# A change to a kernel

A Trainium2 kernel in raw Bass. Each change is traced through the code before it is run; then its result is given, and at the end why.

## The inputs

The reference program's inputs, by name, type and shape:

~~~text
L0_attn_x: float32 [4, 2048, 512]
L0_attn_input_weights: float32 [512, 512]
L0_attn_xis: float32 [512]
L0_attn_proj_matrix: float32 [512, 512]
L0_ffn_router_w: float32 [512, 64]
L0_ffn_gate_w: float32 [64, 512, 256]
L0_ffn_up_w: float32 [64, 512, 256]
L0_ffn_down_w: float32 [64, 256, 512]
L0_ffn_shared_gate_w: float32 [512, 256]
L0_ffn_shared_up_w: float32 [512, 256]
L0_ffn_shared_down_w: float32 [256, 512]
~~~

## The kernel

This version passes the check below. Parts that the changes do not touch are left out, as marked.

~~~python
from contextlib import ExitStack
import concourse.bass as bass
from concourse import mybir
ALU = mybir.AluOpType
ACT = mybir.ActivationFunctionType
F32 = mybir.dt.float32
F32R = mybir.dt.float32r
BF16 = mybir.dt.bfloat16
I32 = mybir.dt.int32
U32 = mybir.dt.uint32
AX_X = mybir.AxisListType.X
P = 128
H = 512
HB = H // P
TOKENS = 8192
GROUP = 512
J = GROUP // P
GROUPS = TOKENS // GROUP
# ... lines 19 to 24 left out
CB = CAP // P
I = 256
IB = I // P
SCALE = 2.5
EPS = 1e-5
# ... lines 30 to 35 stand in the diff
BLOCKS = TOKENS // P
CHUNK = 4
CHUNKS = E // CHUNK
E_COLS = [slice(48, 48 + CAP), slice(32, 32 + CAP)]
class Turn:
    def __init__(self, i, b, odd=0):
        self.i, self.b, self.odd = i, b, odd
        self.n = 2 * i + b
        self.q = 2 * odd + b
    def next(self):
        return Turn(self.i, 1, self.odd) if self.b == 0 else Turn(self.i + 1, 0, 1 - self.odd)
    def prev(self):
        return Turn(self.i, 0, self.odd) if self.b == 1 else Turn(self.i - 1, 1, 1 - self.odd)
def turn(n):
    return Turn(n // 2, n % 2, n // 2 % 2)
def four(i, k):
    return Turn(i + k // 2, k % 2, 1 - k // 2)
def at_least(eng, sem, value):
    if not (isinstance(value, int) and value <= 0):
        eng.wait_ge(sem, value)
def build(nc, x, iw, xis, proj, router_w, gate_w, up_w, down_w, sgate_w, sup_w, sdown_w, out):
    with ExitStack() as ctx:
        def sb(name, shape, dt=F32):
            return ctx.enter_context(nc.sbuf_tensor(name, shape, dt))
        def ps(name, shape):
            return ctx.enter_context(nc.psum_tensor(name, shape, F32))
        def sem(name):
            return ctx.enter_context(nc.semaphore(name))
        rows = nc.dram_tensor("rows", [TOKENS + SPARE, ROW], F32).ap()
# ... lines 65 to 74 left out
        xt_hi = [sb(f"xt_hi{b}", [P, HB, GROUP], F32R) for b in range(2)]
        xt_lo = [sb(f"xt_lo{b}", [P, HB, GROUP], F32R) for b in range(2)]
        feat_hi = sb("feat_hi", [P, HB, GROUP], F32R)
# ... lines 78 to 80 left out
        ident = sb("ident", [P, P])
# ... lines 82 to 98 left out
        xbuf = [sb(f"xbuf{b}", [P, J, H]) for b in range(2)]
        xn = sb("xn", [P, J, H + 1])
# ... lines 101 to 115 left out
        gate_t = sb("gate_t", [P, GROUP])
        gate_a = sb("gate_a", [P, GROUP])
        hid = sb("hid", [P, GROUP])
        shid_hi = hid_hi[:].rearrange("p a b c -> p (a b c)").rearrange("p (i t) -> p i t", i=IB)
        shid_lo = hid_lo[:].rearrange("p a b c -> p (a b c)").rearrange("p (i t) -> p i t", i=IB)
        outs = [sb(f"outs{b}", [P, 2, H]) for b in range(2)]
# ... lines 122 to 140 left out
        slot_token = sb("slot_token", [P, CHUNK, CB])
        slot_spare = sb("slot_spare", [P, CHUNK, CB])
        raw = [sb(f"raw{b}", [P, GU + DN]) for b in range(2)]
# ... lines 144 to 149 stand in the diff
        shared_first = outs[1][:, 0, :].rearrange("p (m i) -> p m i", m=2)
        router_first = outs[1][:, 1, 0:E]
        zeros = outs[0][:].rearrange("p a h -> p (a h)")[:, 0:ROW]
        xe = [xbuf[b][:].rearrange("p j h -> p (j h)")[:, 0:CB * ROW].rearrange("p (c h) -> p c h", c=CB)
# ... lines 154 to 156 left out
        egu_raw = [raw[b][:, 0:GU].rearrange("p (a q i) -> p a i q", q=P, i=IB) for b in range(2)]
        edn_hi = [sdn_hi[:, :], feat_hi[:, 0:IB, :].rearrange("p a b -> p (a b)")]
        edn_lo = [sdn_lo[:, :], feat_lo[:, 0:IB, :].rearrange("p a b -> p (a b)")]
# ... lines 160 to 171 left out
        pads_made = sem("pads_made")
        proj_copied = sem("proj_copied")
# ... lines 174 to 178 left out
        proj_loaded = [sem(f"proj_loaded{half}") for half in range(2)]
        iw_loaded = [sem(f"iw_loaded{half}") for half in range(2)]
# ... lines 181 to 195 left out
        shared_lo_made = sem("shared_lo_made")
        vec_step = sem("vec_step")
        x_loaded = [sem(f"x_loaded{b}") for b in range(2)]
        moments_made = sem("moments_made")
# ... lines 200 to 205 stand in the diff
        xt_hi_made = sem("xt_hi_made")
        xt_lo_made = sem("xt_lo_made")
        dot_done = sem("dot_done")
# ... lines 209 to 212 left out
        up_done = sem("up_done")
# ... lines 214 to 253 left out
        e_hid_lo_made = sem("e_hid_lo_made")
        down_done = sem("down_done")
        e_out_made = sem("e_out_made")
# ... lines 257 to 262 stand in the diff
        chunks_own = counts_d[:, 1:, :].rearrange("(n c) b t -> n b c t", c=CHUNK)
        chunks_prev = counts_d.rearrange("(n c) b t -> n b c t", c=CHUNK)
        block = ctx.enter_context(nc.Block())
        @block.sync
# ... lines 267 to 282 stand in the diff
            def load_shared_down(b):
                sp.dma_start(raw[b][:, GU:].rearrange("p (c h) -> p c h", c=IB),
                             sdown_w.rearrange("(c p) h -> p c h", p=P)).then_inc(dn_loaded[b], 16)
# ... lines 286 to 291 stand in the diff
            def store_counts(g):
                sp.wait_ge(counts_made, g.n + 1)
                for j in range(2):
                    sp.dma_start(counts_groups[g.n, j], counts[g.b][j * E:(j + 1) * E]).then_inc(
                        counts_stored[g.b], 16)
            def load_chunk(n):
                at_least(sp, past_made, n)
                sp.dma_start(counts_own[:], chunks_own[n]).then_inc(chunk_loaded, 16)
                sp.dma_start(counts_prev[:], chunks_prev[n]).then_inc(chunk_loaded, 16)
            def load_residual(g):
                for a in range(2):
                    at_least(sp, out_stored[a], 16 * g.n)
                    sp.dma_start(outs[a][:], x_halves[g.n, a]).then_inc(residual_loaded[a], 16)
# ... lines 305 to 320 stand in the diff
                for half in range(2):
                    at = slice(half * (H // 2 + 1), (H // 2 + 1, H)[half])
                    sp.dma_start(place[:, :, at], source.rearrange("(c p) d -> p c d", p=P)[:, :, at]).then_inc(
                        loaded[half], 16)
            load_x(turn(0))
# ... lines 326 to 329 left out
            for m, source in enumerate((sgate_w, sup_w)):
                sp.dma_start(shared_first[:, m], source[0:1, :].to_broadcast([P, I])).then_inc(
# ... lines 332 to 335 left out
            for c in range(SPARE // P):
                at = slice(TOKENS + c * P, TOKENS + (c + 1) * P)
                sp.dma_start(rows[at, :], zeros).then_inc(table_made, 16)
                sp.dma_start(out[at, :], zeros[:, 0:H]).then_inc(table_made, 16)
# ... lines 340 to 362 stand in the diff
            load_chunk(0)
            load_chunk(1)
            store_out(turn(GROUPS - 1), 0)
            sp.wait_ge(egu_lo_made, 1)
            load_gate_up(0, gate_w[2], up_w[2])
            load_chunk(2)
            store_out(turn(GROUPS - 1), 1)
            def refill(e):
# ... lines 371 to 373 left out
                load_gate_up(b, gate_w[e.n], up_w[e.n])
                sp.wait_ge(edn_hi_made, e.n - 1)
                sp.wait_ge(edn_lo_made, e.n - 1)
                load_down(b, down_w[e.n])
            sp.wait_ge(edn_lo_made, 1)
            load_down(0, down_w[2])
            refill(turn(3))
            with sp.Fori(0, CHUNKS - 3) as m:
                for k in range(CHUNK):
                    refill(Turn(2 * m + 2 + k // 2, k % 2, k // 2))
# ... lines 384 to 387 left out
        @block.scalar
        def _(act):
            copy = ACT.Copy
            def features(s, r, hi, scale=None):
                act.wait_ge(dot_done, HB * s + r + 1)
                at_least(act, feat_lo_made, HB * s + r - 1)
                act.activation(feat[:, r % 2], pmm[r % 2], ACT.Exp, scale=ab[:, r:r + 1]).then_inc(exp_done, 1)
                act.wait_ge(exp_done, HB * s + r + 1)
                if scale is None:
                    act.activation(hi[:, r, :], feat[:, r % 2], copy).then_inc(feat_hi_made, 1)
                else:
                    act.activation(hi[:, r, :], feat[:, r % 2], copy, scale=scale).then_inc(feat_hi_made, 1)
            def hidden(g, i):
                act.wait_ge(gate_done, IB * g.n + i + 1)
                at_least(act, hid_made, IB * g.n + i)
                act.activation(gate_t[:], pmm[0], ACT.Tanh, scale=0.5).then_inc(tanh_done, 1)
            def hidden_hi(g, i):
                act.wait_ge(hid_made, IB * g.n + i + 1)
                act.activation(shid_hi[:, i, :], hid[:], copy).then_inc(hid_hi_made, 1)
            def copy_logits(g):
                act.wait_ge(logits_t_done, g.n + 1)
                at_least(act, chosen_made, g.n)
                act.activation(logits_t, plog[:], copy).then_inc(logits_t_made, 1)
            def exp_logits(g):
                act.wait_ge(logits_done, g.n + 1)
                act.activation(expn[:].rearrange("p j e -> p (j e)"), plog[:, 0:J * E], ACT.Exp,
                               scale=-1.0).then_inc(expn_made, 1)
# ... lines 415 to 420 stand in the diff
                    for e in range(2):
                        for c in range(CB):
                            at = plook[q][:, e, c, 0:P - 1]
# ... lines 424 to 437 stand in the diff
                    sum_signs(0)
                else:
                    copy_logits(nxt)
                    exp_logits(nxt)
                hidden(g, 1)
                hidden_hi(g, 1)
                if last:
                    sum_signs(1)
            act.wait_ge(ab_made, 1)
            act.activation(ab2[:], ab[:], ACT.Exp, scale=2.0).then_inc(ab2_exp, 1)
            def square_sum(r):
                ins = act.activation(square[:] if r % 2 == 0 else gate_t[:], iw_raw[:, r, 0:H], ACT.Square,
# ... lines 450 to 455 left out
            for half in range(2):
                hi_half(1, half, xt_hi[1], (pout2, ptr)[half])
            for half in range(2):
                act.wait_ge(iw_loaded[half], 16)
# ... lines 460 to 462 left out
            act.activation(less_row[:], ppos[0:6, :], copy).then_inc(less_row_made, 1)
            act.wait_ge(iw_sums_turned, 1)
            act.activation(iw_row[:], ppos[0:6, :], copy).then_inc(iw_row_made, 1)
            act.wait_ge(router_less_made, 1)
            act.activation(router[:, :, 0:E], router_raw, copy).then_inc(router_hi_made, 1)
            act.wait_ge(ab2_made, 1)
            features(0, 0, wt_hi, scale=ab2[:, 0:1])
            features(0, 1, wt_hi, scale=ab2[:, 1:2])
            features(0, 2, wt_hi, scale=ab2[:, 2:3])
            for half in range(2):
                hi_half(2, half, xt_hi[0], (pout2, ptr)[half])
            act.wait_ge(shared_less_made, 1)
            act.activation(sgu_hi[:], raw[0][:, 0:GU], copy).then_inc(shared_hi_made, 1)
            features(0, 3, wt_hi, scale=ab2[:, 3:4])
            copy_logits(turn(0))
# ... lines 478 to 484 stand in the diff
                    group(Turn(i, b))
            group(turn(GROUPS - 2))
            group(turn(GROUPS - 1), last=True)
            def gate_up_hi(e):
                act.wait_ge(gu_loaded[e.b], 32 * (e.i + 1))
                act.activation(egu_hi[e.b].rearrange("p (a i q) -> p a i q", i=IB, q=P), egu_raw[e.b],
                               copy).then_inc(egu_hi_made, 1)
            def down_hi(e):
                act.wait_ge(dn_loaded[e.b], 16 * (e.i + (2 if e.b == 0 else 1)))
                act.activation(edn_hi[e.b], raw[e.b][:, GU:], copy).then_inc(edn_hi_made, 1)
            def e_turned_hi(e):
                act.wait_ge(e_turned, e.n + 1)
                act.activation(xt_hi[e.b][:, :, E_COLS[e.b]], ptr_e, copy).then_inc(e_xt_hi_made, 1)
            def e_silu(e):
                act.wait_ge(e_gate_done, e.n + 1)
                at_least(act, e_hid_made, e.n)
                act.activation(gate_t[:], pmm[0], ACT.Silu).then_inc(silu_done, 1)
            def e_hidden_hi(e):
                act.wait_ge(e_hid_made, e.n + 1)
                act.activation(hid_hi[:, e.b].rearrange("p a b -> p (a b)"), hid[:], copy).then_inc(
                    e_hid_hi_made, 1)
            def e_out(e):
                act.wait_ge(slot_w_made, e.n + 1)
                at_least(act, added, 16 * CB * (e.n - 1))
                for c in range(CB):
                    act.wait_ge(down_done, CB * e.n + c + 1)
                    act.activation(outs[e.b][:, c], pout[c], copy, scale=slot_w[e.q][:, c:c + 1]).then_inc(
# ... lines 512 to 526 left out
            act.wait_ge(up_done, IB * GROUPS)
# ... lines 528 to 530 left out
            for b in range(2):
                act.wait_ge(out_stored[b], 16 * GROUPS)
# ... lines 533 to 540 left out
        @block.vector
        def _(dve):
            steps = [0]
            def step(ins, base=0, apart=False):
                ins.then_inc(vec_step, 1)
                steps[0] += 1
                dve.wait_ge(vec_step, base + steps[0])
                if apart:
                    dve.memset(wait_carrier[:], 0.0)
            def split(values, rounded, three, lo, made):
                step(dve.tensor_copy(rounded[:], values[:]))
                at = three[:].rearrange("p c t k -> p t c k")
                for k in range(3):
                    if k != lo:
                        dve.tensor_copy(at[:, :, :, k], rounded[:].bitcast(F32))
                dve.tensor_tensor(at[:, :, :, lo], values[:], rounded[:].bitcast(F32), ALU.subtract).then_inc(made, 1)
            def less_first(dst, source, first):
                return dve.tensor_tensor(dst, source, first, ALU.subtract)
            def lo_half(n, half, hi, lo, psum=ptr):
                dve.wait_ge(xt_hi_made, 2 * n + half + 1)
# ... lines 561 to 566 stand in the diff
                    ins = dve.tensor_tensor(lo[:, r, :], feat[:, r % 2], hi[:, r, :].bitcast(F32), ALU.subtract)
                else:
                    ins = dve.scalar_tensor_tensor(out=lo[:, r, :], in0=feat[:, r % 2], scalar=scale,
                                                   in1=hi[:, r, :].bitcast(F32), op0=ALU.mult,
# ... lines 571 to 577 stand in the diff
            def deviations(g, base):
                dve.wait_ge(moments_made, g.n + 1)
                dve.memset(wait_carrier[:], 0.0)
                for j in range(J):
                    ins = dve.bn_aggr(mean_var[:, j, :], stats[:, j, :])
                step(ins, base)
                step(dve.tensor_scalar(var_eps[:], mean_var[:, :, 1], EPS, None, ALU.add), base)
                step(dve.tensor_scalar(rstd2[:].bitcast(I32), var_eps[:].bitcast(I32), 1, None,
                                       ALU.arith_shift_right), base)
                step(dve.tensor_scalar(rstd[:].bitcast(I32), rstd2[:].bitcast(I32), -1.0,
                                       float(RSQRT_SEED), ALU.mult, ALU.add), base)
                for _ in range(3):
                    step(dve.tensor_tensor(rstd2[:], rstd[:], rstd[:], ALU.mult), base)
                    step(dve.scalar_tensor_tensor(out=rstd2[:], in0=rstd2[:], scalar=-0.5, in1=var_eps[:],
                                                  op0=ALU.mult, op1=ALU.mult), base)
# ... lines 593 to 600 stand in the diff
                ins.then_inc(xn_made, 1)
                step(dve.tensor_tensor(rstd2[:], rstd[:], rstd[:], ALU.mult), base)
                dve.scalar_tensor_tensor(out=xn[:, :, H], in0=mean_var[:, :, 1], scalar=float(H),
                                         in1=rstd2[:], op0=ALU.mult, op1=ALU.mult).then_inc(norm_made, 1)
# ... lines 605 to 655 left out
            def slot_tokens(n):
                for q in range(2):
                    dve.wait_ge(signs_summed, 2 * n + q + 1)
                    at = slice(2 * q, 2 * q + 2)
                    dve.scalar_tensor_tensor(out=slot_token[:, at, :], in0=sign_sum[:, at, :], scalar=0.5,
# ... lines 661 to 663 left out
                dve.scalar_tensor_tensor(out=slot_spare[:], in0=slot_token[:], scalar=float(TOKENS),
# ... lines 665 to 669 left out
            def hidden(g, i, base):
                dve.wait_ge(tanh_done, IB * g.n + i + 1)
                step(dve.scalar_tensor_tensor(out=gate_a[:], in0=gate_t[:], scalar=1.0, in1=pmm[0],
                                              op0=ALU.add, op1=ALU.mult), base)
                dve.wait_ge(up_done, IB * g.n + i + 1)
                at_least(dve, hid_hi_made, IB * g.n + i)
                dve.scalar_tensor_tensor(out=hid[:], in0=gate_a[:], scalar=0.5, in1=pmm[1],
                                         op0=ALU.mult, op1=ALU.mult).then_inc(hid_made, 1)
            def hidden_lo(g, i):
                dve.wait_ge(hid_hi_made, IB * g.n + i + 1)
                dve.tensor_tensor(shid_lo[:, i, :], hid[:], shid_hi[:, i, :].bitcast(F32),
                                  ALU.subtract).then_inc(hid_lo_made, 1)
# ... lines 682 to 684 left out
                tile = outs[j // 2][:, j % 2, :]
                dve.tensor_tensor(tile, pout[j % 2], tile, ALU.add).then_inc(out_free, 1)
            def group(g, base, before_last=False, last=False):
# ... lines 688 to 709 stand in the diff
                    rank_groups(base)
                hidden(g, 1, base)
                if not last:
                    choose(nxt, base)
                hidden_lo(g, 1)
                if last:
                    slot_tokens(0)
                    pass_blocks(1)
                else:
                    weigh(nxt, base)
                output(g, 0)
                output(g, 1)
                if not last:
                    count(nxt)
                if last:
# ... lines 725 to 731 stand in the diff
                else:
                    output(g, 3)
            def gate_up_lo(e):
                dve.wait_ge(egu_hi_made, e.n + 1)
                dve.tensor_tensor(egu_lo[e.b].rearrange("p (a i q) -> p a i q", i=IB, q=P), egu_raw[e.b],
                                  egu_hi[e.b].bitcast(F32).rearrange("p (a i q) -> p a i q", i=IB, q=P),
                                  ALU.subtract).then_inc(egu_lo_made, 1)
            dve.memset(wait_carrier[:], 0.0).then_inc(out_free, 2)
            dve.memset(iw_raw[:, :, H], 0.0).then_inc(pads_made, 1)
# ... lines 741 to 744 left out
            dve.tensor_copy(xn[:, :, H], less[:, 0])
            dve.wait_ge(ab2_exp, 1)
            dve.tensor_scalar(ab2[:], ab2[:], 1.0 / H, None, ALU.mult).then_inc(ab2_made, 1)
            dve.wait_ge(proj_loaded[0], 16)
            dve.tensor_copy(less[:, 1], xbuf[1][:, :, 0])
            less_first(xn[:, :, 1:H // 2 + 1], xbuf[1][:, :, 1:H // 2 + 1],
                       xbuf[1][:, :, 0:1].to_broadcast([P, HB, H // 2])).then_inc(proj_copied, 1)
            dve.wait_ge(proj_loaded[1], 16)
            less_first(xn[:, :, H // 2 + 1:H], xbuf[1][:, :, H // 2 + 1:H],
                       xbuf[1][:, :, 0:1].to_broadcast([P, HB, H // 2 - 1])).then_inc(proj_copied, 1)
            dve.wait_ge(proj_copied, 2)
            split(less, less_r, less3, 1, less_made)
            for half in range(2):
                lo_half(0, half, proj_hi, proj_lo, (ptr, pmm2)[half])
            for half in range(2):
                lo_half(1, half, xt_hi[1], xt_lo[1], (pout2, ptr)[half])
            for half in range(2):
                dve.wait_ge(iw_loaded[half], 16)
# ... lines 763 to 770 left out
            normalise(turn(0), 0)
# ... lines 772 to 778 left out
            dve.tensor_tensor(router[:, :, E:], router_raw, router[:, :, 0:E].bitcast(F32),
                              ALU.subtract).then_inc(router_made, 1)
            features_lo(0, 2, wt_hi, wt_lo, scale=ab2[:, 2:3])
            for half in range(2):
                lo_half(2, half, xt_hi[0], xt_lo[0], (pout2, ptr)[half])
            features_lo(0, 3, wt_hi, wt_lo, scale=ab2[:, 3:4])
            moments(turn(1))
            deviations(turn(1), 0)
            dve.wait_ge(consts_made, 1)
            scores(turn(0), 0)
            def first_group(g, base):
                nxt = g.next()
                features_lo(1, 0, feat_hi, feat_lo)
                normalise(nxt, base)
                features_lo(1, 1, feat_hi, feat_lo)
                best_in_group(base)
                rank_groups(base)
                features_lo(1, 2, feat_hi, feat_lo)
                features_lo(1, 3, feat_hi, feat_lo)
                lo_half(nxt.n + 2, 0, xt_hi[nxt.b], xt_lo[nxt.b])
# ... lines 799 to 804 stand in the diff
                outputs(g, base)
            start, per_group = steps[0], 29
            steps[0] = 0
            first_group(turn(0), start)
            start += steps[0] - per_group
            steps[0] = 0
            group(turn(1), start + per_group)
            with dve.Fori(1, GROUPS // 2 - 1) as i:
                for b in range(2):
                    steps[0] = 0
# ... lines 815 to 823 stand in the diff
                                  ALU.subtract).then_inc(edn_lo_made, 1)
            def slot_weights(e):
                at_least(dve, e_out_made, CB * (e.n - 3))
                dve.tensor_copy(slot_w[e.q][:].unsqueeze(2), xe[e.b][:, :, bass.ds(H + e.n, 1)]).then_inc(
                    slot_w_made, 1)
            def e_turned_lo(e):
                dve.wait_ge(e_xt_hi_made, e.n + 1)
                slot_weights(e)
                dve.tensor_tensor(xt_lo[e.b][:, :, E_COLS[e.b]], ptr_e, xt_hi[e.b][:, :, E_COLS[e.b]].bitcast(F32),
                                  ALU.subtract).then_inc(e_xt_lo_made, 1)
            def e_hidden(e):
                dve.wait_ge(silu_done, e.n + 1)
                dve.wait_ge(e_up_done, e.n + 1)
                at_least(dve, e_hid_hi_made, e.n)
                at_least(dve, e_hid_lo_made, e.n)
                dve.tensor_tensor(hid[:], gate_t[:], pmm[1], ALU.mult).then_inc(e_hid_made, 1)
            def e_hidden_lo(e):
                dve.wait_ge(e_hid_hi_made, e.n + 1)
                dve.tensor_tensor(hid_lo[:, e.b].rearrange("p a b -> p (a b)"), hid[:],
                                  hid_hi[:, e.b].rearrange("p a b -> p (a b)").bitcast(F32),
                                  ALU.subtract).then_inc(e_hid_lo_made, 1)
            def stage(e, next_rows=True, next_weights=True, look=None):
                if next_rows:
                    e_turned_lo(e.next())
                if next_weights:
                    gate_up_lo(e.next())
# ... lines 850 to 855 left out
            output(turn(GROUPS - 1), 3)
# ... lines 857 to 865 left out
        @block.tensor
        def _(pe):
            def products(psum, pairs, first=True, final=True):
                for n, (lh, ll, rh, rl) in enumerate(pairs):
                    pe.matmul(psum, lh, rh, start=first and n == 0, stop=False)
                    pe.matmul(psum, lh, rl, start=False, stop=False)
                    ins = pe.matmul(psum, ll, rh, start=False, stop=final and n == len(pairs) - 1)
                return ins
            def turn_half(n, src, half, psum=ptr, free=None):
# ... lines 875 to 882 stand in the diff
                    ins = pe.transpose(ppos[0:6, c * P:(c + 1) * P], small[:, c].rearrange("p t k -> p (t k)"),
                                       ident[:])
                return ins
            def projected(r, hi, lo, blocks=range(HB), final=False):
                at = slice(r * P, (r + 1) * P)
                return products(pmm[r % 2], [(proj_hi[:, d, at], proj_lo[:, d, at], hi[:, d, :], lo[:, d, :])
                                             for d in blocks], first=0 in blocks, final=final)
# ... lines 890 to 892 left out
            def dense_dots(g, blocks=range(HB)):
                pe.wait_ge(xt_lo_made, 2 * (g.n + 2) + 2)
                for r in blocks:
                    if r < 2:
                        at_least(pe, hid_made, IB * g.n)
                    pe.wait_ge(exp_done, HB * (g.n + 1) + r - 1)
                    projected(r, xt_hi[g.b], xt_lo[g.b], final=True).then_inc(dot_done, 1)
            def shared_products(g, i, m, blocks=range(HB)):
                if 0 not in blocks:
                    pass
                elif i == 0:
                    pe.wait_ge(exp_done, HB * (g.n + 2) - 1 + m)
                else:
                    pe.wait_ge(hid_made, IB * g.n + 1)
                final = HB - 1 in blocks
                at = [slice(m * HB * I + h * I + i * P, m * HB * I + h * I + (i + 1) * P) for h in range(HB)]
                ins = products(pmm[m], [(sgu_hi[:, at[h]], sgu_lo[:, at[h]], xt_hi[g.b][:, h, :],
                                         xt_lo[g.b][:, h, :]) for h in blocks],
                               first=0 in blocks, final=final)
                if final:
                    ins.then_inc((gate_done, up_done)[m], 1)
            def logits(g):
                pe.wait_ge(xt_lo_made, 2 * (g.n + 2) + 2)
# ... lines 916 to 928 left out
            def count(g):
                pe.wait_ge(earlier_made, J * g.n + J)
                at_least(pe, counts_made, g.n)
                for q in range(2):
                    at = ppos[:, q * P:(q + 1) * P]
                    pe.matmul(at, chosen[:, 2 * q:2 * q + 2, :], upto[:], start=True, stop=False)
                    ins = pe.matmul(at, earlier[g.b][:, 2 * q:2 * q + 2, :], ones[:], start=False, stop=True)
                ins.then_inc(counts_done, 1)
            def look_up(n):
                pe.wait_ge(past_made, n + 1)
                at_least(pe, slot_cols_made, n)
# ... lines 940 to 945 left out
            def attention(g, j):
                at = slice(j * P, (j + 1) * P)
                pe.wait_ge(feat_lo_made, HB * (g.n + 2))
                pe.wait_ge(out_free, J * g.n + j + 1)
                products(pout[j % 2], [(feat_hi[:, r, at], feat_lo[:, r, at], wt_hi[:, r, :], wt_lo[:, r, :])
                                          for r in range(HB)], final=False)
            def shared_down(g, j):
                at = slice(j * P, (j + 1) * P)
                pe.wait_ge(hid_lo_made, IB * (g.n + 1))
                products(pout[j % 2], [(shid_hi[:, i, at], shid_lo[:, i, at], sdn_hi[:, i * H:(i + 1) * H],
                                           sdn_lo[:, i * H:(i + 1) * H]) for i in range(IB)],
                         first=False).then_inc(out_done, 1)
            def output(g, j):
                attention(g, j)
                shared_down(g, j)
            def group(g):
# ... lines 962 to 975 stand in the diff
                shared_products(g, 1, 0, (0, 1))
                fold_logits(nxt)
                shared_products(g, 1, 0, (2, 3))
                shared_products(g, 1, 1)
                attention(g, 0)
                attention(g, 1)
                if first:
                    pe.wait_ge(shared_lo_made, 2)
                shared_down(g, 0)
                shared_down(g, 1)
                count(nxt)
                output(g, 2)
                output(g, 3)
            def last_group(g):
# ... lines 990 to 992 left out
                pe.wait_ge(expn_made, GROUPS)
# ... lines 994 to 1001 left out
                output(g, 2)
                attention(g, 3)
# ... lines 1004 to 1019 stand in the diff
            pe.wait_ge(xt_lo_made, 4)
            projected(0, xt_hi[1], xt_lo[1], (2, 3))
# ... lines 1022 to 1024 left out
            projected(1, xt_hi[1], xt_lo[1])
            pe.wait_ge(iw_row_made, 1)
            for r in range(2):
                iw_correction(r)
            for r in range(2, HB):
# ... lines 1030 to 1037 stand in the diff
            pe.wait_ge(router_made, 1)
            logits(turn(0))
            dense_dots(turn(0), (0,))
            pe.wait_ge(consts_made, 1)
            fold_logits(turn(0))
            group(turn(0))
            group(turn(1))
            with pe.Fori(1, GROUPS // 2 - 1) as i:
                for b in range(2):
                    group(Turn(i, b))
            group(turn(GROUPS - 2))
            last_group(turn(GROUPS - 1))
            def e_turn(e):
                pe.wait_ge(gathered[e.b], 16 * CB * (e.i + 1))
                at_least(pe, e_xt_lo_made, e.n)
                for h in range(HB):
                    for c in range(CB):
                        ins = pe.transpose(ptr_e[:, h, c * P:(c + 1) * P], xe[e.b][:, c, h:H:HB],
                                           ident[:])
                ins.then_inc(e_turned, 1)
            def e_gate_up(e, parts=(0, 1)):
                pe.wait_ge(e_xt_lo_made, e.n + 1)
                pe.wait_ge(egu_lo_made, e.n + 1)
                at_least(pe, e_hid_made, e.n)
                for m in parts:
                    for i in range(IB):
                        at = [slice(m * HB * I + h * I + i * P, m * HB * I + h * I + (i + 1) * P)
# ... lines 1065 to 1069 left out
            def e_down(e):
                pe.wait_ge(e_hid_lo_made, e.n + 1)
                pe.wait_ge(edn_lo_made, e.n + 1)
                for c in range(CB):
                    at_least(pe, e_out_made, CB * (e.n - 1) + c + 1)
                    at = slice(c * P, (c + 1) * P)
                    products(pout[c], [
                        (hid_hi[:, e.b, i, at], hid_lo[:, e.b, i, at], edn_hi[e.b][:, i * H:(i + 1) * H],
                         edn_lo[e.b][:, i * H:(i + 1) * H]) for i in range(IB)]).then_inc(down_done, 1)
# ... lines 1079 to 1083 left out
            pe.wait_ge(out_free, 2 + J * GROUPS)
# ... lines 1085 to 1103 left out
        def _(pool):
            steps = [0]
# ... lines 1106 to 1112 left out
            pool.wait_ge(pool_step, steps[0])
# ... lines 1114 to 1125 left out
            pool.wait_ge(pool_step, steps[0])
# ... lines 1127 to 1136 left out
            pool.wait_ge(pool_step, steps[0])
            step(pool.tensor_scalar(slot_half[:], slot_id[:, 0, :], 0.5, None, ALU.add))
            pool.wait_ge(pool_step, steps[0])
            step(pool.memset(jump[BLOCKS:, :, :], 0.0))
            pool.wait_ge(pool_step, steps[0])
# ... lines 1142 to 1144 left out
            pool.tensor_tensor(sgu_lo[:], raw[0][:, 0:GU], sgu_hi[:].bitcast(F32), ALU.subtract).then_inc(
                shared_lo_made, 1)
            pool.wait_ge(shared_hi_made, 2)
            pool.tensor_tensor(sdn_lo[:], raw[0][:, GU:], sdn_hi[:].bitcast(F32), ALU.subtract).then_inc(
                shared_lo_made, 1)
            pool.wait_ge(table_made, 16 * (1 + 2 * SPARE // P))
            last_row = pool.to_reg(TOKENS + SPARE - 1)
            with pool.Fori(0, GROUPS // 2) as i:
                for b in range(2):
                    g = Turn(i, b)
                    pool.wait_ge(chosen_made, g.n + 1)
                    for j in range(J):
                        at_least(pool, earlier_made, J * g.n + j)
# ... lines 1158 to 1160 left out
            def gather(e):
                for c in range(CB):
                    at = CB * e.n + c
                    pool.indirect_dma_start(
                        out=xe[e.b][:, c, :], out_offset=None, in_=rows,
                        in_offset=bass.IndirectOffsetOnAxis(ap=slot_cols[:, at:at + 1], axis=0),
                        bounds_check=last_row, oob_is_err=True).then_inc(gathered[e.b], 16)
            def add_rows(e):
                at_least(pool, added, 16 * CB * e.n)
                for c in range(CB):
                    at = CB * e.n + c
                    pool.wait_ge(e_out_made, at + 1)
                    pool.indirect_dma_start(
                        out=out, out_offset=bass.IndirectOffsetOnAxis(ap=slot_cols[:, at:at + 1], axis=0),
# ... lines 1175 to 1181 stand in the diff
                    pool.wait_ge(slot_cols_made, n // CHUNK + 1)
                if n >= 2:
                    pool.wait_ge(slot_w_made, n - 1)
                gather(turn(n))
                if n == 3:
                    for b in range(2):
                        pool.wait_ge(out_stored[b], 16 * GROUPS)
# ... lines 1189 to 1196 left out
def kernel(**inputs):
# ... lines 1198 to 1207 left out
    args.append(nc.dram_tensor("out_0_dram", (TOKENS + SPARE, H), _mybir.dt.from_np(_np.dtype("float32")),
# ... lines 1209 to 1212 left out
~~~

## The check

Each version is built for the chip and then run in the instruction-level simulator with its race detector on. The run must end, and the outputs must be finite and agree with the reference within bounds. A version can fail by a data race, a semaphore race, a deadlock, NaN or inf, wrong values, a read of memory that it has not written, or a refusal by the build. The simulator fills memory that was never written with NaN and refuses most reads of bytes that still belong to an earlier tile. The race detector takes semaphore waits and drains, with what follows from them, as order. Queue order serves between TensorE's matmuls and transposes, except in the row-tile case below; on another engine it does not order a compute instruction's write after an earlier compute instruction's read, whatever the distance. It also counts as data races, when nothing orders them, two engines on one PSUM bank and 32-partition quadrant, reads included; two matmuls from different row tiles of one tiling mode into one bank and quadrant; and two Pool instructions in which different Q7 cores both read or both write the same 16 partitions, the cores being counted from each operand's start partition. A wait on an engine's compute instruction covers its earlier compute instructions. Most reads of SBUF or PSUM bytes last written under another tensor's name are refused, padding included.

## Change 1, to the kernel above

~~~diff
--- before.py
+++ after.py
@@ -30,6 +30,7 @@
 RSQRT_SEED = 0x5F3759DF
 SLOTS = E * CAP
 SPARE = CAP
+SQ = 32
 ROW = H + E
 GU = 2 * HB * I
 DN = IB * H
@@ -144,6 +145,9 @@
         slot_cols = sb("slot_cols", [P, E * CB], U32)
         slot_w = [sb(f"slot_w{q}", [P, CB]) for q in range(4)]
         router_raw = gate_a[:, 0:HB * E].rearrange("p (c e) -> p c e", c=HB)
+        quad = raw[1][:, 0:J * H]
+        quad_blocks = quad.rearrange("p (k i c) -> p c k i", i=SQ, c=HB)
+        xt_whole = raw[0][:, 0:HB * GROUP].rearrange("p (c t) -> p c t", c=HB)
         square = hid
         iw_raw = raw[1][:, 0:HB * (H + 1)].rearrange("p (c d) -> p c d", c=HB)
         shared_raw = raw[0][:, 0:GU].rearrange("p (m h i) -> p m h i", m=2, h=HB)
@@ -200,6 +204,8 @@
         xn_made = sem("xn_made")
         norm_made = sem("norm_made")
         xn_stored = sem("xn_stored")
+        quad_loaded = sem("quad_loaded")
+        quad_turned = sem("quad_turned")
         w_made = sem("w_made")
         w_stored = sem("w_stored")
         turned = sem("turned")
@@ -257,6 +263,8 @@
         added = sem("added")
         x_groups = x.rearrange("b s h -> (b s) h").rearrange("(g j p) h -> g p j h", j=J, p=P)
         x_halves = x.rearrange("b s h -> (b s) h").rearrange("(g a j p) h -> g a p j h", a=2, j=2, p=P)
+        x_quads = x.rearrange("b s h -> (b s) h").rearrange("(g q j t) h -> g q t j h", q=P // SQ, j=J, t=SQ)
+        rows_quads = rows[0:TOKENS, :].rearrange("(g q j t) h -> g q t j h", q=P // SQ, j=J, t=SQ)
         rows_groups = rows[0:TOKENS, :].rearrange("(g j p) h -> g p j h", j=J, p=P)
         out_halves = out[0:TOKENS, :].rearrange("(g a j p) h -> g a p j h", a=2, j=2, p=P)
         counts_groups = counts_d[:, 1:, :].rearrange("e (g q j) t -> g j e q t", q=2, j=2)
@@ -267,16 +275,19 @@
         def _(sp):
             def load_x(g):
                 sp.dma_start(xbuf[g.b][:], x_groups[g.n]).then_inc(x_loaded[g.b], 16)
+            def load_x_quads(g):
+                for q in range(P // SQ):
+                    sp.dma_start(xbuf[g.b][q:P:P // SQ], x_quads[g.n, q]).then_inc(x_loaded[g.b], 16)
             def load_gate_up(b, gate, up):
                 sp.dma_start(raw[b][:, 0:GU // 2], gate.rearrange("(p c) i -> p (c i)", p=P)).then_inc(
                     gu_loaded[b], 16)
                 sp.dma_start(raw[b][:, GU // 2:GU], up.rearrange("(p c) i -> p (c i)", p=P)).then_inc(
                     gu_loaded[b], 16)
             def load_shifted(place, source, loaded):
-                full = (HB - 1) * P
-                sp.dma_start(place[:, 0:HB - 1], source[1:1 + full].rearrange("(c p) i -> p c i", p=P)).then_inc(
+                full = (P - 1) * HB
+                sp.dma_start(place[0:P - 1], source[1:1 + full].rearrange("(p c) n -> p c n", c=HB)).then_inc(loaded, 16)
+                sp.dma_start(place[P - 1:P, 0:HB - 1], source[1 + full:].rearrange("(p c) n -> p c n", p=1)).then_inc(
                     loaded, 16)
-                sp.dma_start(place[0:P - 1, HB - 1], source[1 + full:]).then_inc(loaded, 16)
                 sp.dma_start(place[P - 1:P, HB - 1], source[0:1]).then_inc(loaded, 16)
             def load_down(b, down):
                 sp.dma_start(raw[b][:, GU:], down.rearrange("(p c) h -> p (c h)", p=P)).then_inc(dn_loaded[b], 16)
@@ -286,6 +297,16 @@
             def store_xn(g):
                 sp.wait_ge(xn_made, g.n + 1)
                 sp.dma_start(rows_groups[g.n][:, :, 0:H], xn[:, :, 0:H]).then_inc(xn_stored, 16)
+            def load_quad(g):
+                sp.wait_ge(xn_made, g.n + 1)
+                sp.wait_ge(norm_made, g.n + 1)
+                at_least(sp, quad_turned, 2 * (g.n - 2))
+                for b in range(HB):
+                    sp.dma_start(quad[b * SQ:(b + 1) * SQ, :], xn[:, :, 1 + b * P:1 + (b + 1) * P]).then_inc(
+                        quad_loaded, 16)
+            def store_xn_quads(g):
+                for q in range(P // SQ):
+                    sp.dma_start(rows_quads[g.n, q][:, :, 0:H], xn[q:P:P // SQ, :, 0:H]).then_inc(xn_stored, 16)
             def store_w(g):
                 sp.wait_ge(w_made, g.n + 1)
                 sp.dma_start(rows_groups[g.n][:, :, H:ROW], weight[:]).then_inc(w_stored, 16)
@@ -305,16 +326,30 @@
             def store_out(g, a):
                 sp.wait_ge(out_free, 2 + J * g.n + 2 * a + 2)
                 sp.dma_start(out_halves[g.n, a], outs[a][:]).then_inc(out_stored[a], 16)
-            def group(g, load=True, last=False):
+            def group(g, first=False):
+                nxt, later = g.next(), Turn(g.i + 1, g.b)
                 load_residual(g)
-                if load:
-                    load_x(Turn(g.i + 1, g.b))
-                if not last:
-                    store_xn(g.next())
+                load_x_quads(later)
+                if first:
+                    store_xn(nxt)
                 store_out(g, 0)
-                if not last:
-                    store_w(g.next())
-                    store_counts(g.next())
+                store_w(nxt)
+                store_counts(nxt)
+                load_quad(later)
+                store_xn_quads(later)
+                store_out(g, 1)
+            def before_last_group(g):
+                nxt = g.next()
+                load_residual(g)
+                sp.wait_ge(quad_turned, 2 * (GROUPS - 2))
+                load_gate_up(1, gate_w[1], up_w[1])
+                load_down(1, down_w[1])
+                sp.wait_ge(xt_lo_made, 2 * (GROUPS + 2))
+                load_gate_up(0, gate_w[0], up_w[0])
+                load_down(0, down_w[0])
+                store_out(g, 0)
+                store_w(nxt)
+                store_counts(nxt)
                 store_out(g, 1)
             sp.dma_start(xis_row[:], xis.rearrange("(c p) -> c p", p=P)).then_inc(xis_loaded, 16)
             for source, place, loaded in ((proj, xbuf[1], proj_loaded), (iw, iw_raw, iw_loaded)):
@@ -340,23 +375,18 @@
             sp.wait_ge(turned, 2)
             load_x(turn(1))
             sp.wait_ge(iw_sums_turned, 1)
-            load_gate_up(1, gate_w[1], up_w[1])
-            load_down(1, down_w[1])
             store_xn(turn(0))
-            sp.wait_ge(shared_lo_made, 2)
-            load_gate_up(0, gate_w[0], up_w[0])
-            load_down(0, down_w[0])
             sp.wait_ge(table_made, 16 * (1 + 2 * SPARE // P))
             store_w(turn(0))
             store_counts(turn(0))
             sp.wait_ge(shared_less_made, 1)
             sp.wait_ge(router_less_made, 1)
-            group(turn(0))
+            group(turn(0), first=True)
             group(turn(1))
             with sp.Fori(1, GROUPS // 2 - 1) as i:
                 for b in range(2):
                     group(Turn(i, b))
-            group(turn(GROUPS - 2), load=False)
+            before_last_group(turn(GROUPS - 2))
             load_residual(turn(GROUPS - 1))
             for b in range(2):
                 sp.wait_ge(counts_stored[b], 32 * GROUPS // 2)
@@ -415,6 +445,11 @@
             def hi_half(n, half, dst, psum=ptr):
                 act.wait_ge(turned, 2 * n + half + 1)
                 act.activation(dst[:, 2 * half:2 * half + 2, :], psum[:], copy).then_inc(xt_hi_made, 1)
+            def hi_quad(g, half):
+                act.wait_ge(quad_turned, 2 * (g.n - 2) + half + 1)
+                act.wait_ge(up_done, IB * (g.n - 1))
+                at = slice(2 * half, 2 * half + 2)
+                act.activation(xt_hi[g.b][:, at, :], xt_whole[:, at, :], copy).then_inc(xt_hi_made, 1)
             def sum_signs(n):
                 for q in range(2):
                     act.wait_ge(lookup_done, 2 * n + q + 1)
@@ -424,14 +459,20 @@
                             ins = act.activation(at, at, ACT.Sign, scale=-1.0, bias=slot_half[:, c:c + 1],
                                                  accum_out=sign_sum[:, 2 * q + e, c:c + 1])
                     ins.then_inc(signs_summed, 1)
-            def group(g, last=False):
+            def group(g, first=False, last=False):
                 nxt = g.next()
-                for r in range(HB):
-                    features(1 + g.n, r, feat_hi)
-                if not last:
+                features(1 + g.n, 0, feat_hi)
+                features(1 + g.n, 1, feat_hi)
+                if not first and not last:
+                    hi_quad(nxt, 0)
+                features(1 + g.n, 2, feat_hi)
+                if not first and not last:
+                    hi_quad(nxt, 1)
+                features(1 + g.n, 3, feat_hi)
+                if first:
                     hi_half(nxt.n + 2, 0, xt_hi[nxt.b])
                 hidden(g, 0)
-                if not last:
+                if first:
                     hi_half(nxt.n + 2, 1, xt_hi[nxt.b])
                 hidden_hi(g, 0)
                 if last:
@@ -478,7 +519,7 @@
             exp_logits(turn(0))
             act.wait_ge(dn_loaded[0], 16)
             act.activation(sdn_hi[:], raw[0][:, GU:], copy).then_inc(shared_hi_made, 1)
-            group(turn(0))
+            group(turn(0), first=True)
             group(turn(1))
             with act.Fori(1, GROUPS // 2 - 1) as i:
                 for b in range(2):
@@ -561,6 +602,17 @@
                 at = slice(2 * half, 2 * half + 2)
                 dve.tensor_tensor(lo[:, at, :], psum[:], hi[:, at, :].bitcast(F32), ALU.subtract).then_inc(
                     xt_lo_made, 1)
+            def turn_quad(g, half):
+                dve.wait_ge(quad_loaded, 16 * HB * (g.n - 1))
+                at_least(dve, xt_hi_made, 2 * (g.n - 1 + 2) + 2)
+                at = slice(2 * half, 2 * half + 2)
+                dve.transpose(xt_whole[:, at, :].rearrange("p c (k i) -> p c k i", i=SQ),
+                              quad_blocks[:, at]).then_inc(quad_turned, 1)
+            def lo_quad(g, half):
+                dve.wait_ge(xt_hi_made, 2 * (g.n + 2) + half + 1)
+                at = slice(2 * half, 2 * half + 2)
+                dve.tensor_tensor(xt_lo[g.b][:, at, :], xt_whole[:, at, :], xt_hi[g.b][:, at, :].bitcast(F32),
+                                  ALU.subtract).then_inc(xt_lo_made, 1)
             def features_lo(s, r, hi, lo, scale=1.0):
                 dve.wait_ge(feat_hi_made, HB * s + r + 1)
                 if isinstance(scale, float):
@@ -571,7 +623,7 @@
                                                    op1=ALU.subtract)
                 ins.then_inc(feat_lo_made, 1)
             def moments(g):
-                dve.wait_ge(x_loaded[g.b], 16 * (g.i + 1))
+                dve.wait_ge(x_loaded[g.b], 16 + 16 * (P // SQ) * g.i)
                 for j in range(J):
                     ins = dve.bn_stats(stats[:, j, :], xbuf[g.b][:, j, :])
                 ins.then_inc(moments_made, 1)
@@ -593,8 +645,12 @@
                     step(dve.scalar_tensor_tensor(out=rstd[:], in0=rstd2[:], scalar=1.5, in1=rstd[:],
                                                   op0=ALU.add, op1=ALU.mult), base)
             def normalise(g, base):
-                dve.wait_ge(turned, 2 * (g.n + 2))
-                at_least(dve, xn_stored, 16 * g.n)
+                if isinstance(g.n, int) and g.n <= 2:
+                    dve.wait_ge(turned, 2 * (g.n + 2))
+                    at_least(dve, xn_stored, 16 * g.n)
+                else:
+                    dve.wait_ge(quad_loaded, 16 * HB * (g.n - 2))
+                    dve.wait_ge(xn_stored, 32 + 16 * (P // SQ) * (g.n - 2))
                 for j in range(J):
                     ins = dve.tensor_scalar(xn[:, j, 0:H], xbuf[g.b][:, j, :], mean_var[:, j, 0:1],
                                             rstd[:, j:j + 1], ALU.subtract, ALU.mult)
@@ -688,22 +744,24 @@
                 nxt = g.next()
                 features_lo(1 + g.n, 0, feat_hi, feat_lo)
                 if not last:
-                    deviations(nxt, base)
+                    turn_quad(nxt, 0)
+                    turn_quad(nxt, 1)
                 features_lo(1 + g.n, 1, feat_hi, feat_lo)
                 if not last:
-                    normalise(nxt, base)
+                    lo_quad(nxt, 0)
                 features_lo(1 + g.n, 2, feat_hi, feat_lo)
+                if not last:
+                    lo_quad(nxt, 1)
                 features_lo(1 + g.n, 3, feat_hi, feat_lo)
                 if last:
                     pass_blocks(0)
-                else:
-                    lo_half(nxt.n + 2, 0, xt_hi[nxt.b], xt_lo[nxt.b])
-                    lo_half(nxt.n + 2, 1, xt_hi[nxt.b], xt_lo[nxt.b])
+                elif not before_last:
+                    moments(Turn(g.i + 1, g.b))
                 hidden(g, 0, base)
                 hidden_lo(g, 0)
                 outputs(g, base, before_last, last)
             def outputs(g, base, before_last=False, last=False):
-                nxt = g.next()
+                nxt, later = g.next(), Turn(g.i + 1, g.b)
                 if not last:
                     scores(nxt, base)
                     best_in_group(base)
@@ -725,7 +783,8 @@
                     gate_up_lo(turn(0))
                     slot_tokens(1)
                 elif not before_last:
-                    moments(Turn(g.i + 1, g.b))
+                    deviations(later, base)
+                    normalise(later, base)
                 output(g, 2)
                 if last:
                     gate_up_lo(turn(1))
@@ -799,6 +858,7 @@
                 choose(g, base)
                 weigh(g, base)
                 lo_half(nxt.n + 2, 1, xt_hi[nxt.b], xt_lo[nxt.b])
+                moments(Turn(g.i + 1, g.b))
                 hidden(g, 0, base)
                 hidden_lo(g, 0)
                 count(g)
@@ -815,9 +875,11 @@
                     group(Turn(i, b), start + per_group * (2 * i + b))
                     assert steps[0] == per_group, steps
             steps[0] = 0
-            group(turn(GROUPS - 2), start + per_group * (GROUPS - 2), before_last=True)
+            start += per_group * (GROUPS - 2)
+            group(turn(GROUPS - 2), start, before_last=True)
+            start += steps[0]
             steps[0] = 0
-            group(turn(GROUPS - 1), start + per_group * (GROUPS - 1), last=True)
+            group(turn(GROUPS - 1), start, last=True)
             def down_lo(e):
                 dve.wait_ge(edn_hi_made, e.n + 1)
                 dve.tensor_tensor(edn_lo[e.b], raw[e.b][:, GU:], edn_hi[e.b].bitcast(F32),
@@ -875,8 +937,8 @@
                 at_least(pe, xt_lo_made, 2 * n + half if free is None else free)
                 for h in range(2):
                     for j in range(J):
-                        at = 1 + (2 * half + h) * P
-                        ins = pe.transpose(psum[:, h, j * P:(j + 1) * P], src[:, j, at:at + P], ident[:])
+                        block = src[:, j, 1 + 2 * half + h::HB]
+                        ins = pe.transpose(psum[:, h, j * P:(j + 1) * P], block, ident[:])
                 ins.then_inc(turned, 1)
             def turn_six(small):
                 for c in range(HB):
@@ -962,14 +1024,14 @@
                 nxt = g.next()
                 first = isinstance(g.n, int) and g.n == 0
                 dense_dots(g, range(1 if first else 0, HB))
-                pe.wait_ge(xn_made, nxt.n + 1)
-                turn_half(nxt.n + 2, xn, 0)
                 if first:
+                    pe.wait_ge(xn_made, nxt.n + 1)
+                    pe.wait_ge(norm_made, nxt.n + 1)
+                    turn_half(nxt.n + 2, xn, 0)
                     pe.wait_ge(shared_lo_made, 1)
                 shared_products(g, 0, 0)
-                pe.wait_ge(norm_made, nxt.n + 1)
-                turn_half(nxt.n + 2, xn, 1)
                 if first:
+                    turn_half(nxt.n + 2, xn, 1)
                     count(g)
                 shared_products(g, 0, 1)
                 logits(nxt)
@@ -1004,16 +1066,15 @@
             pe.wait_ge(ident_made, 1)
             pe.wait_ge(xis_loaded, 16)
             pe.transpose(ppos[:, 0:HB], xis_row[:], ident[0:HB, 0:HB]).then_inc(xis_turned, 1)
-            pe.wait_ge(proj_copied, 1)
+            pe.wait_ge(proj_copied, 2)
             turn_half(0, xn, 0, free=0)
-            pe.wait_ge(proj_copied, 2)
             turn_half(0, xn, 1, psum=pmm2, free=0)
             pe.wait_ge(less_made, 1)
             turn_six(less3).then_inc(less_turned, 1)
-            pe.wait_ge(iw_loaded[0], 16)
+            for half in range(2):
+                pe.wait_ge(iw_loaded[half], 16)
+            pe.wait_ge(pads_made, 1)
             turn_half(1, iw_raw, 0, psum=pout2, free=0)
-            pe.wait_ge(iw_loaded[1], 16)
-            pe.wait_ge(pads_made, 1)
             turn_half(1, iw_raw, 1, free=1)
             pe.wait_ge(xt_lo_made, 3)
             projected(0, xt_hi[1], xt_lo[1], (0, 1))
@@ -1030,8 +1091,8 @@
                 pe.wait_ge(exp_done, r - 1)
                 if r == HB - 1:
                     pe.wait_ge(xn_made, 1)
+                    pe.wait_ge(norm_made, 1)
                     turn_half(2, xn, 0, psum=pout2, free=3)
-                    pe.wait_ge(norm_made, 1)
                     turn_half(2, xn, 1, free=4)
                 projected(r, xt_hi[1], xt_lo[1])
                 iw_correction(r)
@@ -1175,7 +1236,7 @@
                         in_=outs[e.b][:, c, :], in_offset=None, bounds_check=last_row,
                         oob_is_err=True, compute_op=ALU.add).then_inc(added, 16)
             pool.wait_ge(slot_cols_made, 1)
-            pool.wait_ge(xn_stored, 16 * GROUPS)
+            pool.wait_ge(xn_stored, 32 + 16 * (P // SQ) * (GROUPS - 2))
             pool.wait_ge(w_stored, 16 * GROUPS)
             for n in range(E):
                 if n % CHUNK == 0 and n > 0:
~~~

### Trace

1. The hunks, in diff order.
- Constant `SQ = 32`.
- Views: `quad`/`quad_blocks` over `raw[1]`, `xt_whole` over `raw[0]`.
- Semaphores `quad_loaded`, `quad_turned`.
- DRAM views `x_quads`, `rows_quads`.
- SP: `load_x_quads`; `load_shifted` becomes partition-major; `load_quad`, `store_xn_quads`; `group` reordered; `before_last_group` takes the expert 0 and 1 loads; the early loads and the `shared_lo_made` wait go.
- ACT: `hi_quad`; `hi_half` kept for group 0.
- DVE: `turn_quad`, `lo_quad`, new `moments` and `normalise` waits, reordered `group`, `deviations`/`normalise` moved into `outputs`, `moments` added to `first_group`, new step bases.
- PE: strided transposes, stronger early waits, no `xn` transposes after group 0.
- Pool: final `xn_stored` value.

2. Does the feature order agree everywhere? `src[:, j, 1 + 2 * half + h::HB]` with width 513 gives 128 columns for c=0 (1..509) and for c=3 (4..512). Partition p, block c holds feature 1+4p+c. `load_shifted` puts source row 1+4p+c at the same place: 127 partitions, then 3 blocks of partition 127, then row 0 last. Three DMAs as before. It agrees.

3. Is the quad transpose right? `xbuf[q:P:4]` puts token 128q+32j+t at partition 4t+q. `load_quad` flattens (t, q, j, f) into 32 partitions by 2048, so column 128(4q+j)+f and k=4q+j. With f=4i+c, a 32x32 transpose puts feature 1+128b+4i+c at partition 32b+i, token 32k+t. That is 1+4p+c in natural token order. `quad` and `xt_whole` are 2048 wide, within 3072. The DMA pairs [128,4,128] with [32,2048], equal at 65536 elements; the Trainium skill does not say whether the builder wants equal shapes.

4. Semaphore totals. `quad_loaded` gets 64 for each of groups 2..15; `turn_quad(2)` waits 64, `turn_quad(15)` waits 896. `xn_stored` reaches 32+64*14=928, the Pool value. `quad_turned` ends at 28, the `before_last_group` value. `xt_lo_made` ends at 36, the other value there. These counts close.

5. Can a later DMA fill an earlier wait? `load_quad(3)` needs `quad_turned` 2, so DVE has passed its 64 wait. `store_xn_quads(3)` follows `xn_made` 4, and `normalise(3)` waited for 96 first. No mixture occurs.

6. Does `turn_quad(2)` overwrite `raw[0]` under Pool's `sgu_lo` read? `xt_hi_made` 8 needs `turned` 8, and PE issues that last `turn_half` after `pe.wait_ge(shared_lo_made, 1)`. Ordered. Does `turn_quad(g)` overwrite what `lo_quad(g-1)` reads on the same engine? `features_lo(g, 0)` waits for ACT, which waits for `dot_done`, and `dense_dots(g-1)` waits for that `xt_lo_made`. Ordered as well.

7. Is `xt_hi` still read when `hi_quad` writes? For g=2, `up_done` 2 means both halves of group 0 are finished, with earlier TensorE products included. For g=15 it waits 28, groups 0..13. Closed.

8. Step bases: group 14 lacks `deviations` and `normalise`, and `start += steps[0]` counts what it really issued. The first group is counted likewise. In the loop `deviations(later)` and `normalise(later)` replace the same calls for `nxt`, so 29 holds.

9. Does each wait's producer come early enough? Take the steady state first, g=5. DVE runs `moments(turn 7)` after `features_lo`; SP issues `load_x_quads(turn 7)` near the start of its group 5, after `store_out(4, 1)` and the residual loads, which need only outputs of group 4. DVE has issued those before its group 5. No cycle there.

10. Now the first group, whose SP side is different. Added in `first_group` is `moments(Turn(g.i + 1, g.b))`, which for g=0 is turn 2. Its wait is `dve.wait_ge(x_loaded[g.b], 16 + 16 * (P // SQ) * g.i)`, with i=1: `x_loaded[0]` >= 80. `load_x(turn(0))` gives 16. The other 64 come only from `load_x_quads(later)` in SP's `group(turn(0), first=True)`.

11. What does SP pass before that call? The printed order is `store_xn(turn(0))`, the `table_made` wait, `store_w(turn(0))`, `store_counts(turn(0))`, two setup waits, then the group. `store_counts` begins `sp.wait_ge(counts_made, g.n + 1)`, so it needs `counts_made` >= 1.

12. Who can raise `counts_made` to 1? The body of DVE's `count` is left out. PE's `count` raises `counts_done` and itself waits on `counts_made`; its result is in PSUM (`ppos`), which the PSUM page of the Trainium skill says GpSimd and DMA cannot reach. ACT's printed helpers contain no counts copy. That leaves DVE's `count(g)`. In `first_group` the order is `weigh(g, base)`, `lo_half(...)`, `moments(turn 2)`, `hidden(g, 0)`, `hidden_lo(g, 0)`, `count(g)`. No earlier count of group 0 appears.

13. The circle by hand: DVE stands at `x_loaded[0]` >= 80 with the value 16. SP stands at `counts_made` >= 1 with the value 0. DVE cannot reach `count(turn 0)`, and its queue is in order, so nothing behind the wait runs. SP cannot reach `load_x_quads(turn 2)`. Could `store_w(turn(0))` be the blocker instead? `weigh(g)` precedes `moments`, so SP passes it and stops one line later. In the old code `moments` ran in `outputs`, after `count`, so the same SP order was harmless.

14. Remaining places: `before_last_group` waits for `quad_turned` 28 and `xt_lo_made` 36, both met by DVE early in group 14 with no need of SP's later stores. Early PE waits on `proj_copied` 2, both `iw_loaded` and `norm_made` depend on no later PE work.

15. Weighing: the data layout, counts and reuse of `raw` hold on the printed lines. The unequal DMA shapes and the strided DVE transpose leave a small chance of a build refusal. The fault in steps 10 to 13 needs no special schedule: in group 0 SP and DVE wait on each other. The forecast is a deadlock near the start of the run.

Verdict before the run: it deadlocks (chance of passing: 4 in 100).

### Result

The version deadlocked.

~~~text
DeadlockException: Deadlock detected!
simulate(): machine quiescent with 46 timeline(s) still parked — deadlock:
  core 0 I-1442: parked on SemWait { wait: SyncWait { sync_type: semaphore, id: 131, ant_name: Some("x_loaded0"), wait_mode: sem_ge_imm, wait_value: Some(80), wait_reg: None }, receive_overhead_ns: 7 }
  core 0 I-2874: parked on SemWait { wait: SyncWait { sync_type: semaphore, id: 151, ant_name: Some("hid_made"), wait_mode: sem_ge_imm, wait_value: Some(1), wait_reg: None }, receive_overhead_ns: 29 }
[cut]
~~~

## Trying a fix

Step 13 found this: the `x_loaded0` wait for 80 is `moments(turn 2)` in `first_group`, and the `hid_made` wait for 1 stands behind it, as `hidden(g, 0, base)` follows. The call must come after `count(g)`, which frees SP, and before `outputs`, whose `deviations(later, base)` needs it.

~~~diff
--- before.py
+++ after.py
@@ -859,8 +859,8 @@
                 weigh(g, base)
                 lo_half(nxt.n + 2, 1, xt_hi[nxt.b], xt_lo[nxt.b])
-                moments(Turn(g.i + 1, g.b))
                 hidden(g, 0, base)
                 hidden_lo(g, 0)
                 count(g)
+                moments(Turn(g.i + 1, g.b))
                 outputs(g, base)
             start, per_group = steps[0], 29
~~~

With `count(g)` first, `counts_made` reaches 1, SP passes `store_counts(turn(0))` and `load_x_quads` brings `x_loaded0` to 80. `moments` still precedes `deviations` of turn 2, and no printed step count changes. The new risk is small. Most doubt lies in what the deadlock hid: the 32x32 transposes, the reshaping DMAs and the reuse of `raw` had not run. Their printed counts and orders close, so a pass is likelier than not. Chance of passing: 77 in 100.

The patched version passed the check.

The run confirms that with `moments` after `count(g)` the kernel ends and agrees with the reference; the patched version was not run on a chip. The patch cures the fault and gives up only the early place of turn 2's moments in group 0. "must come after `count(g)`" is too strong: SP's first load of turn 2 could instead go ahead of `store_counts(turn(0))`, after `store_xn(turn(0))`.

## Why change 1 failed

The deciding rule comes from the code's waits and each engine's program order: a wait may not stand ahead of work that the engine raising its semaphore must see first. Before the change the first group's `moments` ran in `outputs`, behind `count(g)`, and that place protected these lines. The Trainium skill's page on debugging hangs lists unsatisfiable semaphore waits as a cause of hangs, so a chip would hang too (not run).

The trace in hindsight. The forecast was right, by the true cause; steps 10 to 13 decided it. The totals of step 4 hold on a recount, and so does the last `quad_loaded` wait, 896. Step 12 inferred the producer of `counts_made` by elimination, since the body of `count` is left out; the message and the patched version's pass fit it. The program reached simulation, which settles the doubts of steps 3 and 15: the builder accepted the unequal DMA shapes and the strided transpose. The patched version keeps both.

To carry over. When a load wait is moved earlier on one engine, list every wait that the issuing engine passes before that load, in the steady state and in each special-cased group, and check that none needs work queued behind the moved wait.
